# Narrower start-up waits for weights and zero fills in the projection and scan phases

A Trainium2 kernel in raw Bass, reviewed for correctness before it was run.

## The reference

~~~python
import numpy as np
import jax
import jax.numpy as jnp
def _softmax(x, axis=-1):
    return jax.nn.softmax(x, axis=axis)
def _gelu(x):
    return jax.nn.gelu(x, approximate=True)
def _silu(x):
    return jax.nn.silu(x)
def _sigmoid(x):
    return jax.nn.sigmoid(x)
def _layernorm(x, axis=-1, eps=1e-05):
    m = jnp.mean(x, axis=axis, keepdims=True)
    v = jnp.var(x, axis=axis, keepdims=True)
    return (x - m) / jnp.sqrt(v + eps)
def _scatter_add(tgt, idx, src, axis=0):
    return tgt.at[idx].add(src)
def _segment_sum(src, seg, n):
    return jax.ops.segment_sum(src, seg, n)
kernel_name = 'mk_seq_postln_d2_jaxref_r4_781a82'
def setup_inputs(seed: int=0):
    np.random.seed(seed)
    _w = jnp.asarray
    def _L0_attn_setup():
        import jax, jax.numpy as jnp
        import numpy as np
        from jax import lax
        DIM, D_STATE, D_CONV, NUM_HEADS, EXPAND = (256, 128, 4, 1, 2)
        D_INNER = EXPAND * DIM
        BATCH, SEQ = (4, 1024)
        def _silu(v):
            return v * jax.nn.sigmoid(v)
        key = jax.random.key(seed)
        ks = jax.random.split(key, 7)
        s = 0.02
        return {'x': jax.random.normal(ks[0], (BATCH, SEQ, DIM), jnp.float32), 'in_proj_w': jax.random.normal(ks[1], (2 * D_INNER, DIM), jnp.float32) * s, 'conv_w': jax.random.normal(ks[2], (D_INNER, 1, D_CONV), jnp.float32) * s, 'conv_b': jnp.zeros((D_INNER,), jnp.float32), 'x_proj_w': jax.random.normal(ks[3], (2 * D_STATE + NUM_HEADS, D_INNER), jnp.float32) * s, 'dt_proj_w': jax.random.normal(ks[4], (D_INNER, NUM_HEADS), jnp.float32) * s, 'dt_proj_b': jnp.zeros((D_INNER,), jnp.float32), 'A_log': jnp.tile(jnp.log(jnp.arange(1, D_STATE + 1, dtype=jnp.float32)), (NUM_HEADS, 1)), 'norm_w': jnp.ones((D_INNER,), jnp.float32), 'out_proj_w': jax.random.normal(ks[5], (DIM, D_INNER), jnp.float32) * s}
    _L0_attn_in = _L0_attn_setup()
    def _L0_ffn_setup():
        import jax, jax.numpy as jnp
        import numpy as np
        D_IN, D_HID = (256, 1024)
        def _ternary(key, shape):
            return jax.random.randint(key, shape, -1, 2).astype(jnp.float32)
        def _tlin(x, w, s):
            return jnp.einsum('bsi,oi->bso', x, w) * s
        key = jax.random.key(seed)
        ks = jax.random.split(key, 12)
        inv = lambda fan: 1.0 / np.sqrt(fan).astype(np.float32)
        return {'x': jax.random.normal(ks[0], (4, 512, D_IN), dtype=jnp.float32), 'w1_w': _ternary(ks[1], (D_HID, D_IN)), 'w1_s': jax.random.uniform(ks[2], (D_HID,), dtype=jnp.float32) * inv(D_IN), 'w2_w': _ternary(ks[3], (D_HID, D_IN)), 'w2_s': jax.random.uniform(ks[4], (D_HID,), dtype=jnp.float32) * inv(D_IN), 'h1_w': _ternary(ks[5], (D_HID, D_HID)), 'h1_s': jax.random.uniform(ks[6], (D_HID,), dtype=jnp.float32) * inv(D_HID), 'h2_w': _ternary(ks[7], (D_HID, D_HID)), 'h2_s': jax.random.uniform(ks[8], (D_HID,), dtype=jnp.float32) * inv(D_HID), 'w3_w': _ternary(ks[9], (D_IN, D_HID)), 'w3_s': jax.random.uniform(ks[10], (D_IN,), dtype=jnp.float32) * inv(D_HID)}
    _L0_ffn_in = _L0_ffn_setup()
    def _L1_attn_setup():
        import jax, jax.numpy as jnp
        import numpy as np
        FP32_EPS = 1.1920929e-07
        def rms_norm(x):
            return x * jax.lax.rsqrt(jnp.mean(x * x, axis=-1, keepdims=True) + FP32_EPS)
        key = jax.random.key(seed)
        k1, k2, k3, k4 = jax.random.split(key, 4)
        n_embd, n_qkv = (256, 256)
        B, T = (4, 2048)
        def casted_init(k, out_f, in_f):
            s = 3.0 ** 0.5 * in_f ** (-0.5)
            return jax.random.uniform(k, (out_f, in_f), jnp.float32, -s, s)
        return {'x': jax.random.normal(k1, (B, T, n_embd), jnp.float32), 'w_qkv': casted_init(k2, 3 * n_qkv, n_embd), 'w_swiglu': casted_init(k3, 2 * n_embd, n_qkv), 'w_out': casted_init(k4, n_embd, n_embd)}
    _L1_attn_in = _L1_attn_setup()
    def _L1_ffn_setup():
        import jax, jax.numpy as jnp
        import numpy as np
        E = 8
        K = 2
        D = 256
        key = jax.random.key(seed)
        k0, k1, k2, k3 = jax.random.split(key, 4)
        x = jax.random.normal(k0, (2, 512, D), dtype=jnp.float32)
        gate_w = jax.random.normal(k1, (D, E), dtype=jnp.float32) * 0.02
        fc_w = jax.random.normal(k2, (E, D, 4 * D), dtype=jnp.float32) * 0.02
        proj_w = jax.random.normal(k3, (E, 4 * D, D), dtype=jnp.float32) * 0.02
        return {'x': x, 'gate_w': gate_w, 'fc_w': fc_w, 'proj_w': proj_w}
    _L1_ffn_in = _L1_ffn_setup()
    _d = {'L0_attn_x': _L0_attn_in['x'], 'L0_attn_in_proj_w': _L0_attn_in['in_proj_w'], 'L0_attn_conv_w': _L0_attn_in['conv_w'], 'L0_attn_conv_b': _L0_attn_in['conv_b'], 'L0_attn_x_proj_w': _L0_attn_in['x_proj_w'], 'L0_attn_dt_proj_w': _L0_attn_in['dt_proj_w'], 'L0_attn_dt_proj_b': _L0_attn_in['dt_proj_b'], 'L0_attn_A_log': _L0_attn_in['A_log'], 'L0_attn_norm_w': _L0_attn_in['norm_w'], 'L0_attn_out_proj_w': _L0_attn_in['out_proj_w'], 'L0_ffn_w1_w': _L0_ffn_in['w1_w'], 'L0_ffn_w1_s': _L0_ffn_in['w1_s'], 'L0_ffn_w2_w': _L0_ffn_in['w2_w'], 'L0_ffn_w2_s': _L0_ffn_in['w2_s'], 'L0_ffn_h1_w': _L0_ffn_in['h1_w'], 'L0_ffn_h1_s': _L0_ffn_in['h1_s'], 'L0_ffn_h2_w': _L0_ffn_in['h2_w'], 'L0_ffn_h2_s': _L0_ffn_in['h2_s'], 'L0_ffn_w3_w': _L0_ffn_in['w3_w'], 'L0_ffn_w3_s': _L0_ffn_in['w3_s'], 'L1_attn_w_qkv': _L1_attn_in['w_qkv'], 'L1_attn_w_swiglu': _L1_attn_in['w_swiglu'], 'L1_attn_w_out': _L1_attn_in['w_out'], 'L1_ffn_gate_w': _L1_ffn_in['gate_w'], 'L1_ffn_fc_w': _L1_ffn_in['fc_w'], 'L1_ffn_proj_w': _L1_ffn_in['proj_w']}
    _x0 = _d['L0_attn_x']
    _d['L0_attn_x'] = jax.random.normal(jax.random.fold_in(jax.random.key(seed), 1), (8, 512, 256), dtype=_x0.dtype)
    del _x0
    return _d
def reference(L0_attn_x, L0_attn_in_proj_w, L0_attn_conv_w, L0_attn_conv_b, L0_attn_x_proj_w, L0_attn_dt_proj_w, L0_attn_dt_proj_b, L0_attn_A_log, L0_attn_norm_w, L0_attn_out_proj_w, L0_ffn_w1_w, L0_ffn_w1_s, L0_ffn_w2_w, L0_ffn_w2_s, L0_ffn_h1_w, L0_ffn_h1_s, L0_ffn_h2_w, L0_ffn_h2_s, L0_ffn_w3_w, L0_ffn_w3_s, L1_attn_w_qkv, L1_attn_w_swiglu, L1_attn_w_out, L1_ffn_gate_w, L1_ffn_fc_w, L1_ffn_proj_w):
    def _L0_attn_ref(x, in_proj_w, conv_w, conv_b, x_proj_w, dt_proj_w, dt_proj_b, A_log, norm_w, out_proj_w):
        import jax, jax.numpy as jnp
        import numpy as np
        from jax import lax
        DIM, D_STATE, D_CONV, NUM_HEADS, EXPAND = (256, 128, 4, 1, 2)
        D_INNER = EXPAND * DIM
        BATCH, SEQ = (4, 1024)
        def _silu(v):
            return v * jax.nn.sigmoid(v)
        batch, seq, dim = x.shape
        d_inner = conv_w.shape[0]
        d_conv = conv_w.shape[2]
        num_heads, d_state = A_log.shape
        xz = jnp.einsum('btd,ed->bte', x, in_proj_w)
        x_inner, z = jnp.split(xz, 2, axis=-1)
        x_nch = jnp.transpose(x_inner, (0, 2, 1))
        x_conv = lax.conv_general_dilated(x_nch, conv_w, window_strides=(1,), padding=[(d_conv - 1, 0)], dimension_numbers=('NCH', 'OIH', 'NCH'), feature_group_count=d_inner)
        x_conv = jnp.transpose(x_conv, (0, 2, 1)) + conv_b
        x_conv = _silu(x_conv)
        x_dbl = jnp.einsum('btd,ed->bte', x_conv, x_proj_w)
        dt = x_dbl[..., :num_heads]
        Bm = x_dbl[..., num_heads:num_heads + d_state]
        Cm = x_dbl[..., num_heads + d_state:]
        dt = jax.nn.softplus(jnp.einsum('bth,dh->btd', dt, dt_proj_w) + dt_proj_b)
        A = -jnp.exp(A_log)
        A_mean = jnp.mean(A, axis=0)
        def step(h, inp):
            u_t, dt_t, B_t, C_t = inp
            dA = jnp.exp(dt_t[:, :, None] * A_mean)
            dB = dt_t[:, :, None] * B_t[:, None, :]
            h = dA * h + dB * u_t[:, :, None]
            y_t = jnp.einsum('bds,bs->bd', h, C_t)
            return (h, y_t)
        xs = (jnp.transpose(x_conv, (1, 0, 2)), jnp.transpose(dt, (1, 0, 2)), jnp.transpose(Bm, (1, 0, 2)), jnp.transpose(Cm, (1, 0, 2)))
        h0 = jnp.zeros((batch, d_inner, d_state), x.dtype)
        _, ys = lax.scan(step, h0, xs)
        y = jnp.transpose(ys, (1, 0, 2))
        eps = jnp.finfo(y.dtype).eps
        y = y * lax.rsqrt(jnp.mean(jnp.square(y), axis=-1, keepdims=True) + eps) * norm_w
        y = y * _silu(z)
        return jnp.einsum('btd,od->bto', y, out_proj_w)
    def _L0_ffn_ref(x, w1_w, w1_s, w2_w, w2_s, h1_w, h1_s, h2_w, h2_s, w3_w, w3_s):
        import jax, jax.numpy as jnp
        import numpy as np
        D_IN, D_HID = (256, 1024)
        def _ternary(key, shape):
            return jax.random.randint(key, shape, -1, 2).astype(jnp.float32)
        def _tlin(x, w, s):
            return jnp.einsum('bsi,oi->bso', x, w) * s
        h = jax.nn.silu(_tlin(x, w1_w, w1_s)) * _tlin(x, w2_w, w2_s)
        h = jax.nn.gelu(_tlin(h, h1_w, h1_s), approximate=False)
        h = jax.nn.gelu(_tlin(h, h2_w, h2_s), approximate=False)
        return _tlin(h, w3_w, w3_s)
    def _L1_attn_ref(x, w_qkv, w_swiglu, w_out):
        import jax, jax.numpy as jnp
        import numpy as np
        FP32_EPS = 1.1920929e-07
        def rms_norm(x):
            return x * jax.lax.rsqrt(jnp.mean(x * x, axis=-1, keepdims=True) + FP32_EPS)
        qkv = jnp.einsum('btd,ed->bte', rms_norm(x), w_qkv)
        q, k, v = jnp.split(qkv, 3, axis=-1)
        q = rms_norm(q)
        k = rms_norm(k)
        w = jnp.exp(k)
        kv = w * v
        w = jnp.cumsum(w, axis=1)
        kv = jnp.cumsum(kv, axis=1)
        y = kv / (w + 1e-06)
        y = jax.nn.sigmoid(q) * y
        uv = jnp.einsum('bte,fe->btf', y, w_swiglu)
        u, g = jnp.split(uv, 2, axis=-1)
        return x + jnp.einsum('btd,ed->bte', u * jax.nn.silu(g), w_out)
    def _L1_ffn_ref(x, gate_w, fc_w, proj_w):
        import jax, jax.numpy as jnp
        import numpy as np
        E = 8
        K = 2
        D = 256
        orig_shape = x.shape
        d = orig_shape[-1]
        xt = x.reshape(-1, d)
        gates = jax.nn.softmax(xt @ gate_w, axis=-1)
        top_v, top_i = jax.lax.top_k(gates, K)
        top_v = top_v / jnp.sum(top_v, axis=-1, keepdims=True)
        h = jnp.einsum('nd,edf->enf', xt, fc_w)
        h = jax.nn.gelu(h, approximate=False)
        eo = jnp.einsum('enf,efd->end', h, proj_w)
        eo_nt = jnp.swapaxes(eo, 0, 1)
        sel = jnp.take_along_axis(eo_nt, top_i[:, :, None], axis=1)
        out = jnp.sum(sel * top_v[:, :, None], axis=1)
        return out.reshape(orig_shape)
    x = L0_attn_x
    x = _layernorm(x + _L0_attn_ref(x, L0_attn_in_proj_w, L0_attn_conv_w, L0_attn_conv_b, L0_attn_x_proj_w, L0_attn_dt_proj_w, L0_attn_dt_proj_b, L0_attn_A_log, L0_attn_norm_w, L0_attn_out_proj_w), axis=-1)
    x = _layernorm(x + _L0_ffn_ref(x, L0_ffn_w1_w, L0_ffn_w1_s, L0_ffn_w2_w, L0_ffn_w2_s, L0_ffn_h1_w, L0_ffn_h1_s, L0_ffn_h2_w, L0_ffn_h2_s, L0_ffn_w3_w, L0_ffn_w3_s), axis=-1)
    x = _layernorm(x + _L1_attn_ref(x, L1_attn_w_qkv, L1_attn_w_swiglu, L1_attn_w_out), axis=-1)
    x = _layernorm(x + _L1_ffn_ref(x, L1_ffn_gate_w, L1_ffn_fc_w, L1_ffn_proj_w), axis=-1)
    return x
_drawn_inputs = setup_inputs
def setup_inputs(seed=0):
    import zlib
    import numpy as np
    out = dict(_drawn_inputs(seed))
    spreads = {'L0_attn_conv_b': (0.0, 0.1),
     'L0_attn_dt_proj_b': (0.0, 0.8),
     'L0_attn_norm_w': (1.0, 0.6)}
    factors = {'L0_attn_conv_w': 5.396,
     'L0_attn_dt_proj_w': 8.0,
     'L0_attn_A_log': 8.0,
     'L0_ffn_w1_w': 8.0,
     'L0_ffn_w1_s': 8.0,
     'L0_ffn_w2_w': 8.0,
     'L0_ffn_w2_s': 8.0,
     'L0_ffn_h1_w': 8.0,
     'L0_ffn_h1_s': 8.0,
     'L0_ffn_h2_w': 8.0,
     'L0_ffn_h2_s': 8.0,
     'L0_ffn_w3_w': 8.0,
     'L0_ffn_w3_s': 8.0,
     'L1_attn_w_qkv': 4.914,
     'L1_attn_w_swiglu': 3.786,
     'L1_attn_w_out': 3.838}
    for name, (base, spread) in spreads.items():
        noise = np.random.default_rng([zlib.crc32(name.encode()), seed]).standard_normal(out[name].shape)
        drawn = base * np.exp(spread * noise) if base else spread * noise
        out[name] = jnp.asarray(drawn.astype(out[name].dtype))
    for name, factor in factors.items():
        out[name] = (out[name] * factor).astype(out[name].dtype)
    return out
~~~

## The kernel before

This version passed the check below.

Parts that the change does not touch are left out, as marked.

~~~python
from contextlib import ExitStack
import concourse.bass as bass
from concourse import mybir
import numpy as np
F32 = mybir.dt.float32
BF16 = mybir.dt.bfloat16
U32 = mybir.dt.uint32
ALU = mybir.AluOpType
ACT = mybir.ActivationFunctionType
AX = mybir.AxisListType.X
P = 128
BATCH, SEQ, DIM = 8, 512, 256
INNER = 512
STATE = 128
TAPS = 4
HID = 1024
EXPERTS = 8
TT = SEQ // P
KD = DIM // P
KI = INNER // P
KH = HID // P
PARTS = 3
BLK = 32
BANK = 512
NORMS = 3
TILES = BATCH * TT
JOBS = 2 * BATCH + EXPERTS
RUN = JOBS - 1
LN_EPS = 1e-5
RMS_EPS = 1.1920929e-07
FIRST = 1
def hold(eng, passed):
    eng.sem_inc(passed, 1)
def project_phase(nc, bank, d, used):
    with ExitStack() as ctx:
        def sb(name, shape, dt=F32):
            return ctx.enter_context(nc.sbuf_tensor(name, shape, dt))
        counts = []
        def dma_sem(name):
            used.append(nc.alloc_semaphore(name))
            return used[-1]
        def sem(name):
            counts.append(dma_sem(name))
            return counts[-1]
        wx = sb("p_wx", [P, KD, INNER])
        wbc = sb("p_wbc", [P, KI, 2 * STATE + 1])
        cw = sb("p_cw", [P, KI, TAPS])
        cb = sb("p_cb", [P, KI])
        dtw = sb("p_dtw", [P, INNER])
        dtb = sb("p_dtb", [P, INNER])
        ident = sb("p_ident", [P, P])
        xT = sb("p_xT", [P, KD, SEQ])
        xpad = sb("p_xpad", [P, KI, SEQ + TAPS - 1])
        conv = sb("p_conv", [P, KI, SEQ])
        xc = sb("p_xc", [P, KI, SEQ])
        bc = sb("p_bc", [P, 2, SEQ])
        r = sb("p_r", [P, TT])
        pre = sb("p_pre", [P, TT, INNER])
        mag = sb("p_mag", [P, TT, INNER])
        one = sb("p_one", [P, TT, INNER])
        lnw = sb("p_lnw", [P, TT, INNER])
        val = sb("p_val", [P, 2, TT, INNER])
        rest = sb("p_rest", [P, 2, TT, INNER])
        part = sb("p_part", [P, 2, PARTS, TT, INNER], BF16)
        w_in = dma_sem("p_w_in")
        x_in = dma_sem("p_x_in")
        pad0 = sem("p_pad0")
        xi_ps = sem("p_xi_ps")
        xi_cp = sem("p_xi_cp")
        tap = sem("p_tap")
        xc_ok = sem("p_xc_ok")
        bc_ps = sem("p_bc_ps")
        bc_cp = sem("p_bc_cp")
        bc_free = sem("p_bc_free")
        part_free = sem("p_part_free")
        bc_out = dma_sem("p_bc_out")
        r_ps = sem("p_r_ps")
        r_cp = sem("p_r_cp")
        u_ps = sem("p_u_ps")
        pre_ok = sem("p_pre_ok")
        abs_ok = sem("p_abs_ok")
        exp_ok = sem("p_exp_ok")
        one_ok = sem("p_one_ok")
        ln_ok = sem("p_ln_ok")
        err_ok = sem("p_err_ok")
        log_ok = sem("p_log_ok")
        val_ok = sem("p_val_ok")
        hi_ok = sem("p_hi_ok")
        rest_ok = sem("p_rest_ok")
        mid_ok = sem("p_mid_ok")
        lo_ok = sem("p_lo_ok")
        part_out = dma_sem("p_part_out")
        U0 = 4
        block = ctx.enter_context(nc.Block())
        @block.sync
        def _(sp):
            for q in counts:
                sp.sem_inc(q, FIRST)
            for dst, src in ((wx, "wxT"), (cw, "conv_w"), (cb, "conv_b"), (wbc, "wbcT"),
                             (dtw, "dt_w"), (dtb, "dt_b"), (ident, "ident")):
                sp.dma_start(dst[:], d[src]).then_inc(w_in, 16)
            with sp.Fori(0, BATCH) as s:
                for c in range(2):
                    sp.wait_ge(bc_cp, FIRST + s * 2 + c + 1)
                    sp.dma_start(d["BC"][s * 2 + c], bc[:, c]).then_inc(bc_out, 16)
                sp.wait_ge(bc_out, 16 * 2 * (s + 1))
                sp.sem_inc(bc_free, 1)
                for v in range(2):
                    for c, ok in enumerate((hi_ok, mid_ok, lo_ok)):
                        sp.wait_ge(ok, FIRST + s * 2 + v + 1)
                        hold(sp, pad0)
                        sp.dma_start(d["STEP_SEQ"][v, c, s], part[:, v, c]).then_inc(part_out, 16)
                sp.wait_ge(part_out, 16 * 2 * PARTS * (s + 1))
                sp.sem_inc(part_free, 1)
        @block.gpsimd
        def _(pool):
            pool.dma_start(xT[:], d["xT"][0]).then_inc(x_in, 16)
            def cut(s):
                for v in range(2):
                    pool.wait_ge(mid_ok, FIRST + (s - 1) * 2 + v + 1)
                    pool.wait_ge(hi_ok, FIRST + s * 2 + v + 1)
                    pool.tensor_tensor(rest[:, v], val[:, v], part[:, v, 0], ALU.subtract).then_inc(rest_ok, 1)
                for v in range(2):
                    pool.wait_ge(mid_ok, FIRST + s * 2 + v + 1)
                    pool.wait_ge(rest_ok, FIRST + s * 2 + v + 1)
                    pool.tensor_tensor(part[:, v, 2], rest[:, v], part[:, v, 1], ALU.subtract).then_inc(lo_ok, 1)
            def load(s):
                pool.wait_ge(xi_ps, FIRST + s * KI)
                pool.dma_start(xT[:], d["xT"][s]).then_inc(x_in, 16)
            load(1)
            with pool.Fori(1, BATCH - 1) as s:
                load(s + 1)
                cut(s - 1)
            cut(BATCH - 2)
            cut(BATCH - 1)
        @block.tensor
        def _(pe):
            pe.wait_ge(w_in, 16 * 7)
            def inner(s):
                pe.wait_ge(x_in, 16 * (s + 1))
                pe.wait_ge(xi_cp, FIRST + s * KI)
                for e in range(KI):
                    for k in range(KD):
                        mm = pe.matmul(bank[:, e], wx[:, k, e * P:(e + 1) * P], xT[:, k],
                                       start=(k == 0), stop=(k == KD - 1))
                    mm.then_inc(xi_ps, 1)
            def products(s):
                pe.wait_ge(val_ok, FIRST + s * 2)
                pe.wait_ge(xc_ok, FIRST + (s + 1) * KI)
                for i in range(TT):
                    for k in range(KI):
                        mm = pe.matmul(bank[:, U0 + 2, i:i + 1], xc[:, k, i * P:(i + 1) * P], wbc[:, k, 0:1],
                                       start=(k == 0), stop=(k == KI - 1))
                mm.then_inc(r_ps, 1)
                for c in range(2):
                    for k in range(KI):
                        mm = pe.matmul(bank[:, U0 + c], wbc[:, k, 1 + c * STATE:1 + (c + 1) * STATE],
                                       xc[:, k], start=(k == 0), stop=(k == KI - 1))
                    mm.then_inc(bc_ps, 1)
                for i in (3, 2, 0, 1):
                    if i < 2:
                        pe.wait_ge(bc_cp, FIRST + s * 2 + i + 1)
                    if i == 2:
                        pe.wait_ge(r_cp, FIRST + s + 1)
                    for k in range(KI):
                        mm = pe.transpose(bank[:, U0 + i, k * P:(k + 1) * P], xc[:, k, i * P:(i + 1) * P],
                                          ident[:])
                mm.then_inc(u_ps, 1)
            inner(0)
            with pe.Fori(0, BATCH - 1) as s:
                inner(s + 1)
                products(s)
            products(BATCH - 1)
        @block.scalar
        def _(act):
            def inner(s):
                act.wait_ge(pad0, FIRST + 1)
                act.wait_ge(tap, FIRST + s * KI * TAPS)
                for e in range(KI):
                    act.wait_ge(xi_ps, FIRST + s * KI + e + 1)
                    act.activation(xpad[:, e, TAPS - 1:], bank[:, e], ACT.Copy).then_inc(xi_cp, 1)
            def silu(s):
                act.wait_ge(u_ps, FIRST + s)
                for e in range(KI):
                    act.wait_ge(tap, FIRST + (s * KI + e + 1) * TAPS)
                    act.activation(xc[:, e], conv[:, e], ACT.Silu).then_inc(xc_ok, 1)
            def b_and_c(s):
                act.wait_ge(bc_free, FIRST + s)
                for c in range(2):
                    act.wait_ge(bc_ps, FIRST + s * 2 + c + 1)
                    act.activation(bc[:, c], bank[:, U0 + c], ACT.Copy).then_inc(bc_cp, 1)
            def softplus(s):
                act.wait_ge(pre_ok, FIRST + (s + 1) * TT)
                act.wait_ge(log_ok, FIRST + s)
                act.activation(mag[:], pre[:], ACT.Abs).then_inc(abs_ok, 1)
# ... lines 196 to 199 left out
            def first_parts(s):
                act.wait_ge(part_free, FIRST + s)
                for v in range(2):
                    act.wait_ge(val_ok, FIRST + s * 2 + v + 1)
                    act.activation(part[:, v, 0], val[:, v], ACT.Copy).then_inc(hi_ok, 1)
            def second_parts(s):
                for v in range(2):
                    act.wait_ge(rest_ok, FIRST + s * 2 + v + 1)
                    act.activation(part[:, v, 1], rest[:, v], ACT.Copy).then_inc(mid_ok, 1)
            inner(0)
            silu(0)
            b_and_c(0)
            with act.Fori(1, BATCH) as s:
                inner(s)
                softplus(s - 1)
                silu(s)
                first_parts(s - 1)
                b_and_c(s)
                second_parts(s - 1)
            softplus(BATCH - 1)
            first_parts(BATCH - 1)
            second_parts(BATCH - 1)
        @block.vector
        def _(dve):
            dve.memset(xpad[:, :, 0:TAPS - 1], 0.0).then_inc(pad0, 1)
            dve.wait_ge(w_in, 16 * 7)
            dve.wait_ge(pad0, FIRST + 1)
            def taps(s, e):
                if e == 0:
                    dve.wait_ge(xc_ok, FIRST + s * KI)
                dve.wait_ge(xi_cp, FIRST + s * KI + e + 1)
                for t in range(TAPS):
                    if t == 0:
                        dve.tensor_scalar(conv[:, e], xpad[:, e, 0:SEQ], cw[:, e, 0:1], cb[:, e:e + 1],
                                          ALU.mult, ALU.add).then_inc(tap, 1)
                    else:
                        dve.wait_ge(tap, FIRST + (s * KI + e) * TAPS + t)
                        dve.scalar_tensor_tensor(out=conv[:, e], in0=xpad[:, e, t:t + SEQ],
                                                 scalar=cw[:, e, t:t + 1], in1=conv[:, e],
                                                 op0=ALU.mult, op1=ALU.add).then_inc(tap, 1)
            def column(s):
                dve.wait_ge(r_ps, FIRST + s + 1)
                dve.tensor_copy(r[:, :], bank[:, U0 + 2, 0:TT]).then_inc(r_cp, 1)
            def argument(s):
                dve.wait_ge(r_cp, FIRST + s + 1)
                for i in range(TT):
                    dve.scalar_tensor_tensor(out=pre[:, i], in0=dtw[:], scalar=r[:, i:i + 1], in1=dtb[:],
                                             op0=ALU.mult, op1=ALU.add).then_inc(pre_ok, 1)
            def one_more(s):
                dve.wait_ge(exp_ok, FIRST + s + 1)
                dve.wait_ge(err_ok, FIRST + s)
# ... lines 251 to 283 left out
LANES = 4
TEAMS = BATCH // LANES
GROUP = 4
CHUNKS = BLK // GROUP
UNITS = LANES * BLK
READS = LANES * CHUNKS
HALVES = 2
TURNS = SEQ // (HALVES * BLK)
POOL_COLS = 352
DT_BANKS, V_BANKS, Y_BANKS = 2, 4, LANES // 2
A_SLOTS = 8
H_SLOTS = 2 * LANES * GROUP
CREDIT = HALVES * UNITS
AHEAD = 2
STORES = Y_BANKS * GROUP
COPY_AT = (12, 19)
STORE_AT = tuple(range(24, 24 + 12 * STORES, 12))
def scan_phase(nc, bank, d, used):
    with ExitStack() as ctx:
        def sb(name, shape, dt=F32):
            return ctx.enter_context(nc.sbuf_tensor(name, shape, dt))
        def sem(name):
            used.append(nc.alloc_semaphore(name))
            return used[-1]
        pick = sb("s_pick", [P, BLK, P], BF16)
        a_log = sb("s_a_log", [P, 1])
        a_neg = sb("s_a_neg", [P, 2])
        step = sb("s_step", [P, HALVES, LANES, 2, INNER], BF16)
        bcol = sb("s_bcol", [P, HALVES, LANES, BLK])
        ccol = sb("s_ccol", [P, HALVES, LANES, BLK])
        cdiag = sb("s_cdiag", [P, HALVES, LANES, GROUP, CHUNKS, 32])
        decay = sb("s_decay", [P, A_SLOTS, INNER])
        kept = sb("s_kept", [P, LANES, INNER])
        h = sb("s_h", [P, H_SLOTS, INNER])
        y = sb("s_y", [P, Y_BANKS, INNER])
        w_in = sem("s_w_in")
        zeroed = sem("s_zeroed")
        a_ok = sem("s_a_ok")
        in_blk = [sem(f"s_in_blk{k}") for k in range(HALVES)]
        diag_ok = sem("s_diag_ok")
        dt_ps = sem("s_dt_ps")
        v_ps = sem("s_v_ps")
        decay_ok = sem("s_decay_ok")
        pool_kept = sem("s_pool_kept")
        dve_kept = sem("s_dve_kept")
        h_ok = sem("s_h_ok")
        h_zero = sem("s_h_zero")
        read_ok = sem("s_read_ok")
        y_cp = sem("s_y_cp")
        y_out = sem("s_y_out")
        filled = sem("s_filled")
        passed = sem("s_passed")
        sp_passed = sem("s_sp_passed")
        block = ctx.enter_context(nc.Block())
        DT0, V0, Y0 = 0, DT_BANKS, DT_BANKS + V_BANKS
        IN_ONE = LANES * (2 * PARTS + 2) * 16
        def turns(team, it):
            return team * TURNS + it
        @block.sync
        def _(sp):
            sp.dma_start(pick[:], d["pick"]).then_inc(w_in, 16)
            sp.dma_start(a_log[:], d["A_log"]).then_inc(w_in, 16)
            with sp.Fori(0, TEAMS) as team:
                with sp.Fori(0, TURNS) as it:
                    n = turns(team, it)
                    for k in range(HALVES):
                        sp.wait_ge(h_ok, n * (HALVES * UNITS) + CREDIT + (k + 1 - HALVES) * UNITS)
                        hold(sp, sp_passed)
                        sp.wait_ge(diag_ok, n * (HALVES * LANES) + CREDIT + (k + 1 - HALVES) * LANES)
                        hold(sp, sp_passed)
                        for b in range(LANES):
                            s = team * LANES + b
                            for v in range(2):
                                for c in range(PARTS):
                                    sp.dma_start(step[c * BLK:(c + 1) * BLK, k, b, v],
                                                 d["STEP_BLK"][v, c, s * (SEQ // BLK) + it * HALVES + k]
                                                 ).then_inc(in_blk[k], 16)
                            for c, dst in ((0, bcol), (1, ccol)):
                                sp.dma_start(dst[:, k, b],
                                             d["BC"][s * 2 + c, :, bass.ds((it * HALVES + k) * BLK, BLK)]
                                             ).then_inc(in_blk[k], 16)
        @block.tensor
        def _(pe):
            pe.sem_inc(read_ok, CREDIT - LANES)
            pe.wait_ge(w_in, 32)
            pe.wait_ge(zeroed, 3)
            for j in range(Y_BANKS):
                for q in range(GROUP):
                    pe.matmul(bank[q * 32:(q + 1) * 32, Y0 + j], cdiag[:, 0, 0, q, 0], h[:, 0],
                              start=True, stop=False)
            def read_out(n, g, b):
                k, c = g // CHUNKS % HALVES, g % CHUNKS
                pe.wait_ge(h_ok, n * (HALVES * UNITS) + CREDIT + (g + 1) * GROUP * LANES - LANES + b + 1)
                if c == 0:
                    pe.wait_ge(diag_ok, (n * HALVES + k) * LANES + CREDIT + b + 1)
                if c == 0 and b % 2 == 0:
                    pe.wait_ge(y_cp, (n * HALVES + k) * Y_BANKS + CREDIT + b // 2 + 1)
                for q in range(GROUP):
                    slot = ((g * GROUP + q) * LANES + b) % H_SLOTS
                    mm = pe.matmul(bank[q * 32:(q + 1) * 32, Y0 + b // 2], cdiag[:, k, b, q, c],
                                   h[:, slot], start=(c == 0 and b % 2 == 0),
                                   stop=(c == CHUNKS - 1 and b % 2 == 1))
                mm.then_inc(read_ok, 1)
            with pe.Fori(0, TEAMS) as team:
                with pe.Fori(0, TURNS) as it:
                    n = turns(team, it)
                    u0 = n * (HALVES * UNITS)
                    def broadcast_dt(u):
                        k, t, b = u // UNITS, u % UNITS // LANES, u % LANES
                        if u % UNITS == 0:
                            pe.wait_ge(in_blk[k], (n + 1) * IN_ONE)
                        pe.wait_ge(decay_ok, u0 + CREDIT + u + 1 - DT_BANKS)
                        pe.matmul(bank[:, DT0 + u % DT_BANKS], pick[:, t], step[:, k, b, 0],
                                  start=True, stop=True).then_inc(dt_ps, 1)
                    for u in range(AHEAD):
                        broadcast_dt(u)
                    for u in range(HALVES * UNITS):
# ... lines 401 to 403 left out
                        pe.wait_ge(h_ok, u0 + CREDIT + u + 1 - V_BANKS)
                        pe.matmul(bank[:, V0 + u % V_BANKS], pick[:, t], step[:, k, b, 1],
                                  start=True, stop=True).then_inc(v_ps, 1)
                        if b == LANES - 1:
                            g = k * CHUNKS + t // GROUP
                            if g:
                                read_out(n, g - 1, t % GROUP)
                            elif t == 0:
                                for q in range(LANES):
# ... lines 413 to 416 left out
        def _(act):
# ... lines 418 to 420 left out
            act.wait_ge(y_out, 16)
            act.wait_ge(w_in, 32)
            act.activation(a_neg[:, 0:1], a_log[:], ACT.Exp).then_inc(a_ok, 1)
            act.wait_ge(a_ok, 1)
            act.activation(a_neg[:, 1:2], a_neg[:, 0:1], ACT.Copy, scale=-1.0).then_inc(a_ok, 1)
            act.wait_ge(a_ok, 2)
            def y_copy(m, j):
                act.wait_ge(read_ok, m * READS + CREDIT - (LANES - 2 * j - 2))
                act.wait_ge(y_out, m * (STORES * 16) + 16)
                act.activation(y[:, j], bank[:, Y0 + j], ACT.Copy).then_inc(y_cp, 1)
            def y_store(m, i):
                j, q = i // GROUP, i % GROUP
                act.wait_ge(y_cp, m * Y_BANKS + CREDIT + j + 1)
                act.dma_start(d["Y_BLK"][m, j, q], y[q * 32:q * 32 + 2 * CHUNKS, j]).then_inc(y_out, 16)
# ... lines 435 to 437 left out
                    u0 = n * (HALVES * UNITS)
                    for u in range(HALVES * UNITS):
                        act.wait_ge(dt_ps, u0 + u + 1)
                        act.wait_ge(pool_kept, u0 + CREDIT + u + 1 - A_SLOTS)
                        act.wait_ge(dve_kept, u0 + CREDIT + u + 1 - A_SLOTS)
                        act.activation(decay[:, u % A_SLOTS], bank[:, DT0 + u % DT_BANKS], ACT.Exp,
                                       scale=a_neg[:, 1:2]).then_inc(decay_ok, 1)
                        k, late = u // UNITS, u % UNITS
                        if late in COPY_AT:
                            y_copy(n * HALVES + k, COPY_AT.index(late))
                        if late in STORE_AT:
                            y_store(n * HALVES + k, STORE_AT.index(late))
            last = TEAMS * TURNS * HALVES
            for j in range(Y_BANKS):
                y_copy(last, j)
            for i in range(STORES):
                y_store(last, i)
            act.wait_ge(y_out, 16 + (last + 1) * STORES * 16)
        def kept_waits(eng, team, u0, u):
            eng.wait_ge(decay_ok, u0 + CREDIT + u + 1)
            eng.wait_ge(h_ok, u0 + CREDIT + u + 1 - LANES)
            if u < LANES:
                eng.wait_ge(h_zero, (team + 1) * LANES)
        @block.gpsimd
        def _(pool):
            pool.memset(step[PARTS * BLK:], 0.0).then_inc(zeroed, 1)
            for i in range(JOBS * SEQ // (BATCH * SEQ)):
                pool.dma_start(d["SLOTS_FILL"][i], d["x_rows"]).then_inc(filled, 16)
            pool.sem_inc(pool_kept, CREDIT)
            pool.sem_inc(diag_ok, CREDIT)
            with pool.Fori(0, TEAMS) as team:
                with pool.Fori(0, TURNS) as it:
                    n = turns(team, it)
                    u0 = n * (HALVES * UNITS)
                    def diagonals(k):
                        pool.wait_ge(in_blk[k], (n + 1) * IN_ONE)
                        pool.wait_ge(zeroed, 3)
                        pool.wait_ge(read_ok, (n * HALVES + k + 1 - HALVES) * READS + CREDIT)
                        for b in range(LANES):
                            flat = cdiag[:, k, b].rearrange("p q c m -> p q (c m)")
                            first = b % 2 * CHUNKS
                            hold(pool, passed)
                            pool.tensor_copy(flat[:, :, first:first + 33 * (CHUNKS - 1) + 1:33],
                                             ccol[:, k, b].rearrange("p (c q) -> p q c", q=GROUP)
                                             ).then_inc(diag_ok, 1)
                    for u in range(HALVES * UNITS):
                        if u % UNITS == LANES:
                            diagonals(u // UNITS)
                        kept_waits(pool, team, u0, u)
                        pool.tensor_tensor(kept[:, u % LANES, 0:POOL_COLS], decay[:, u % A_SLOTS, 0:POOL_COLS],
                                           h[:, (u - LANES) % H_SLOTS, 0:POOL_COLS], ALU.mult).then_inc(pool_kept, 1)
            pool.wait_ge(filled, 16 * (JOBS * SEQ // (BATCH * SEQ)))
        @block.vector
        def _(dve):
            dve.memset(cdiag[:], 0.0).then_inc(zeroed, 1)
            dve.memset(h[:], 0.0).then_inc(zeroed, 1)
            dve.sem_inc(dve_kept, CREDIT)
            dve.sem_inc(h_ok, CREDIT)
            with dve.Fori(0, TEAMS) as team:
                dve.wait_ge(read_ok, team * (TURNS * HALVES * READS) + CREDIT)
                for b in range(LANES):
                    dve.memset(h[:, H_SLOTS - LANES + b], 0.0).then_inc(h_zero, 1)
                with dve.Fori(0, TURNS) as it:
                    n = turns(team, it)
                    u0 = n * (HALVES * UNITS)
                    def keep(u):
                        kept_waits(dve, team, u0, u)
                        dve.tensor_tensor(kept[:, u % LANES, POOL_COLS:], decay[:, u % A_SLOTS, POOL_COLS:],
                                          h[:, (u - LANES) % H_SLOTS, POOL_COLS:], ALU.mult).then_inc(dve_kept, 1)
                    keep(0)
                    for u in range(HALVES * UNITS):
                        k, t, b = u // UNITS, u % UNITS // LANES, u % LANES
                        if u + 1 < HALVES * UNITS:
                            keep(u + 1)
                        dve.wait_ge(pool_kept, u0 + CREDIT + u + 1)
                        dve.wait_ge(dve_kept, u0 + CREDIT + u + 1)
                        dve.wait_ge(v_ps, u0 + u + 1)
                        if u % (GROUP * LANES) == b:
                            dve.wait_ge(read_ok, n * (HALVES * READS) + CREDIT
                                        + (u // (GROUP * LANES) - 2) * LANES + b + 1)
                        if u % UNITS == 0:
                            dve.wait_ge(in_blk[k], (n + 1) * IN_ONE)
                        dve.scalar_tensor_tensor(out=h[:, u % H_SLOTS], in0=bank[:, V0 + u % V_BANKS],
                                                 scalar=bcol[:, k, b, t:t + 1], in1=kept[:, b],
                                                 op0=ALU.mult, op1=ALU.add).then_inc(h_ok, 1)
def mix_phase(nc, bank, d):
    with ExitStack() as ctx:
        def sb(name, shape, dt=F32):
            return ctx.enter_context(nc.sbuf_tensor(name, shape, dt))
        def sem(name):
            return ctx.enter_context(nc.semaphore(name))
# ... lines 529 to 555 left out
        DMA_SEMS = "y_in x_in xT_in out_dma".split()
        COUNTS = """const_ok z_ps z_ok sq rs_ln rs_ok g1 g_ok gT_ps gT_ok o_ps xt_ps xt_a xt_v res_ok
# ... lines 558 to 560 left out
        PER_NORM = "pre st_ok mv_ok ln_l ln_ok lnx".split()
# ... lines 562 to 564 left out
        WEIGHTS = {"gate": ("wz", "norm_w", "ident", "wo"), "mlp_in": ("w1", "w2", "s1", "s2"),
                   "mlp_1": ("h1", "sh1"), "mlp_2": ("h2", "sh2", "w3", "s3"), "attn": ("qkv", "swi", "wout")}
        w_in = {stage: sem("m_w_" + stage) for stage in WEIGHTS}
        def weights_in(eng, stage):
            eng.wait_ge(w_in[stage], 16 * len(WEIGHTS[stage]))
        def gated(s):
            return BATCH if isinstance(s, int) and s == BATCH - 1 else s + 2
        @block.sync
        def _(sp):
# ... lines 574 to 576 left out
            def load(s):
                sp.wait_ge(S("o_ps"), FIRST + s * TT)
                if s >= 2:
                    sp.wait_ge(S("at_ps"), FIRST + (s - 1) * TT)
                for k in range(P // BLK):
                    sp.dma_start(yt[k * BLK:(k + 1) * BLK], d["Y_SEQ"][s // LANES, s % LANES, k]
                                 ).then_inc(S("y_in"), 16)
                sp.wait_ge(S("lnx", 0), FIRST + s * TT)
# ... lines 585 to 590 left out
            for k in WEIGHTS["gate"]:
                sp.dma_start(w[k][:], d[k]).then_inc(w_in["gate"], 16)
            load(0)
            load(1)
# ... lines 595 to 599 left out
        def _(pool):
# ... lines 601 to 603 left out
            for stage in list(WEIGHTS)[1:]:
                for k in WEIGHTS[stage]:
                    pool.dma_start(w[k][:], d[k]).then_inc(w_in[stage], 16)
            def keep(s):
                pool.wait_ge(S("lnx", 0), FIRST + (s + 1) * TT)
# ... lines 609 to 617 left out
        def _(pe):
            def product(dst, lhs, rhs, n):
                for k in range(n):
                    mm = pe.matmul(dst, lhs(k), rhs(k), start=(k == 0), stop=(k == n - 1))
                return mm
            def half(first, i):
                return bank[:, first + i // 2, i % 2 * DIM:(i % 2 + 1) * DIM]
            def turn(src, ready, s, first):
                for i in range(TT):
                    pe.wait_ge(ready, FIRST + s * TT + i + 1)
                    for k in range(KD):
                        mm = pe.transpose(bank[:, first + k, i * P:(i + 1) * P],
                                          src[:, i, k * P:(k + 1) * P], w["ident"][:])
                return mm
            def z(s, attended):
# ... lines 633 to 765 left out
            body(BATCH - 1, True, False)
            for step in (turn_attended, q_and_k, k_and_v, q_turned, swiglu, attended):
                step(BATCH - 1)
        @block.scalar
        def _(act):
            act.wait_ge(S("const_ok"), FIRST + 2)
            def inverse_root(dst, src, scale, eps, ln_sem, ok_sem, n):
                act.activation(dst, src, ACT.Ln, bias=eps, scale=scale).then_inc(ln_sem, 1)
                act.wait_ge(ln_sem, FIRST + n + 1)
                act.activation(dst, dst, ACT.Exp, scale=-0.5).then_inc(ok_sem, 1)
            def norm(s, m):
                act.wait_ge(S("mv_ok", m), FIRST + (s + 1) * TT)
                inverse_root(rstd[:, m], mv[:, m, :, 1], 1.0, eps_ln, S("ln_l", m), S("ln_ok", m), s)
            def mean_square(s):
                act.wait_ge(S("y_in"), 16 * (P // BLK) * (s + 1))
                for i in range(TT):
                    act.activation(gT[:, i], yt[:, i], ACT.Square, accum_out=sm[:, i:i + 1]).then_inc(S("sq"), 1)
# ... lines 783 to 888 left out
            norm(BATCH - 1, 1)
            for step in (mean_square_x, attended_out, mean_square_qk, exp_k, exp_q, silu_g):
                step(BATCH - 1)
            norm(BATCH - 1, 2)
        @block.vector
        def _(dve):
            def statistics(s, m, src):
                for i in range(TT):
                    dve.wait_ge(S("pre", m), FIRST + s * TT + i + 1)
                    dve.bn_stats(st[:, m, i], src[:, i]).then_inc(S("st_ok", m), 1)
                for i in range(TT):
                    dve.wait_ge(S("st_ok", m), FIRST + s * TT + i + 1)
                    hold(dve, S("passed"))
                    dve.bn_aggr(mv[:, m, i], st[:, m, i]).then_inc(S("mv_ok", m), 1)
            def normed(s, m, src, dst):
                dve.wait_ge(S("mv_ok", m), FIRST + (s + 1) * TT)
                dve.wait_ge(S("ln_ok", m), FIRST + s + 1)
                for i in range(TT):
                    dve.tensor_scalar(dst[:, i], src[:, i], mv[:, m, i, 0:1], rstd[:, m, i:i + 1],
                                      ALU.subtract, ALU.mult).then_inc(S("lnx", m), 1)
            def gate(s):
# ... lines 910 to 1041 left out
            normed(last, 1, x2, x2)
            for step in (to_unit, attended_out, unit_qk, attend, swiglu, add_attended):
                step(last)
LEAD = 4
def expert_phase(nc, bank, d, out):
    with ExitStack() as ctx:
        def sb(name, shape, dt=F32):
            return ctx.enter_context(nc.sbuf_tensor(name, shape, dt))
        def sem(name):
            return ctx.enter_context(nc.semaphore(name))
# ... lines 1052 to 1080 left out
        eps = sb("e_eps", [P, 1])
        w_in = sem("e_w_in")
        x_in = [sem(f"e_x_in{s}") for s in range(BATCH)]
        turn_ps, turn_a, turn_v, lg_ps = sem("e_turn_ps"), sem("e_turn_a"), sem("e_turn_v"), sem("e_lg_ps")
# ... lines 1085 to 1101 left out
        NW = len(names)
# ... lines 1103 to 1105 left out
        def _(sp):
            for k in names:
                sp.dma_start(w[k][:], d[k]).then_inc(w_in, 16)
            for s in range(BATCH):
                sp.dma_start(x[:, s * TT:(s + 1) * TT], d["MIXED"][s]).then_inc(x_in[s], 16)
# ... lines 1111 to 1166 left out
        def _(pe):
            for q in (T_ps, up_ps, down_ps):
                pe.sem_inc(q, LEAD)
            def product(dst, lhs, rhs, n):
                for k in range(n):
                    mm = pe.matmul(dst, lhs(k), rhs(k), start=(k == 0), stop=(k == n - 1))
                return mm
            def logits(s):
# ... lines 1175 to 1180 left out
                mm.then_inc(lg_ps, 1)
            pe.wait_ge(w_in, 16 * NW)
            for s in range(BATCH):
                pe.wait_ge(x_in[s], 16)
# ... lines 1185 to 1274 left out
        def _(dve):
# ... lines 1276 to 1298 left out
            dve.wait_ge(atf_ok, 1)
            dve.wait_ge(w_in, 16 * NW)
            lane = w["lane"][:].rearrange("p (c e) -> p c e", e=EXPERTS)
            for k in range(2):
# ... lines 1303 to 1395 left out
def block_kernel(nc, d, out):
    with ExitStack() as ctx:
        bank = ctx.enter_context(nc.psum_tensor("bank", [P, 8, BANK], F32))
        step = nc.dram_tensor("step_parts", (2 * PARTS * BATCH * SEQ, INNER), BF16, kind="Internal").ap()
        bcm = nc.dram_tensor("b_and_c", (BATCH * 2 * STATE, SEQ), F32, kind="Internal").ap()
        y = nc.dram_tensor("y_scan", (LANES * BLK + BATCH * SEQ, INNER), F32, kind="Internal").ap()
        d = dict(d)
        d["STEP_BLK"] = step.rearrange("(v c n p) d -> v c n p d", v=2, c=PARTS, p=BLK)
        d["STEP_SEQ"] = step.rearrange("(v c s i p) d -> v c s p i d", v=2, c=PARTS, i=TT, p=P)
        d["BC"] = bcm.rearrange("(n p) t -> n p t", p=P)
        d["Y_BLK"] = y.rearrange("(m j r q) d -> m j q r d", j=Y_BANKS, r=2 * CHUNKS, q=GROUP)
        d["Y_SEQ"] = y[LANES * BLK:].rearrange("(g i k b r) d -> g b k r i d", g=TEAMS, k=P // BLK,
                                               b=LANES, r=BLK)
        mixed = nc.dram_tensor("mixed", (BATCH, P, TT, DIM), F32, kind="Internal").ap()
        slots = nc.dram_tensor("slots", (JOBS * SEQ, DIM), F32, kind="Internal").ap()
        outs = nc.dram_tensor("expert_out", (RUN * SEQ, DIM), F32, kind="Internal").ap()
# ... lines 1412 to 1426 left out
def kernel(**inputs):
# ... lines 1428 to 1436 left out
    x = g["L0_attn_x"]
    w_in = g["L0_attn_in_proj_w"]
    xp = g["L0_attn_x_proj_w"]
    pick = np.zeros((P, BLK, P), np.float32)
    for c in range(PARTS):
        for t in range(BLK):
            pick[c * BLK + t, t] = 1.0
    arrays = {
        "xT": x.transpose(0, 2, 1).reshape(BATCH, KD, P, SEQ).transpose(0, 2, 1, 3),
        "x_tiles": x.reshape(BATCH, TT, P, DIM).transpose(0, 2, 1, 3),
        "wxT": tall(w_in[:INNER].T), "wz": tall(w_in[INNER:].T), "wbcT": tall(xp.T),
        "conv_w": tall(g["L0_attn_conv_w"][:, 0]), "conv_b": col(g["L0_attn_conv_b"]),
        "dt_w": row(g["L0_attn_dt_proj_w"]), "dt_b": row(g["L0_attn_dt_proj_b"]),
# ... lines 1450 to 1459 left out
        "lane": row(np.tile(np.arange(EXPERTS, dtype=np.float32), TILES)),
        "before": np.triu(np.ones((P, P), np.float32), 1), "ones": np.ones((P, P), np.float32),
        "fresh": row(np.tile((np.arange(TILES) > 0).astype(np.float32), EXPERTS)),
# ... lines 1463 to 1467 left out
    for k, a in arrays.items():
        a = np.ascontiguousarray(a)
        feed[f"in_{k}"] = a
        d[k] = nc.dram_tensor(f"in_{k}", a.shape, mybir.dt.from_np(a.dtype), kind="ExternalInput").ap()
    out = nc.dram_tensor("out", (BATCH, P, TT, DIM), F32, kind="ExternalOutput").ap()
# ... lines 1473 to 1476 left out
~~~

## The change

The change lets the first matmuls of two phases start sooner. In the projection phase the input-projection weight gets its own DMA semaphore, so TensorE can run the first sequence's inner projection while the other six weights still load. In the scan phase the clearing of `cdiag` moves from VectorE to GpSimd, and VectorE clears only the upper half of the state ring `h`. The shared zero-fill semaphore is split by engine, and the matmuls that open the Y banks read a slot from the cleared half.

~~~diff
--- before.py
+++ after.py
@@ -61,8 +61,9 @@
         lnw = sb("p_lnw", [P, TT, INNER])
         val = sb("p_val", [P, 2, TT, INNER])
         rest = sb("p_rest", [P, 2, TT, INNER])
         part = sb("p_part", [P, 2, PARTS, TT, INNER], BF16)
+        wx_in = dma_sem("p_wx_in")
         w_in = dma_sem("p_w_in")
         x_in = dma_sem("p_x_in")
         pad0 = sem("p_pad0")
         xi_ps = sem("p_xi_ps")
@@ -97,9 +98,9 @@
             for q in counts:
                 sp.sem_inc(q, FIRST)
             for dst, src in ((wx, "wxT"), (cw, "conv_w"), (cb, "conv_b"), (wbc, "wbcT"),
                              (dtw, "dt_w"), (dtb, "dt_b"), (ident, "ident")):
-                sp.dma_start(dst[:], d[src]).then_inc(w_in, 16)
+                sp.dma_start(dst[:], d[src]).then_inc(wx_in if src == "wxT" else w_in, 16)
             with sp.Fori(0, BATCH) as s:
                 for c in range(2):
                     sp.wait_ge(bc_cp, FIRST + s * 2 + c + 1)
                     sp.dma_start(d["BC"][s * 2 + c], bc[:, c]).then_inc(bc_out, 16)
@@ -134,9 +135,9 @@
             cut(BATCH - 2)
             cut(BATCH - 1)
         @block.tensor
         def _(pe):
-            pe.wait_ge(w_in, 16 * 7)
+            pe.wait_ge(wx_in, 16)
             def inner(s):
                 pe.wait_ge(x_in, 16 * (s + 1))
                 pe.wait_ge(xi_cp, FIRST + s * KI)
                 for e in range(KI):
@@ -166,8 +167,9 @@
                         mm = pe.transpose(bank[:, U0 + i, k * P:(k + 1) * P], xc[:, k, i * P:(i + 1) * P],
                                           ident[:])
                 mm.then_inc(u_ps, 1)
             inner(0)
+            pe.wait_ge(w_in, 16 * 6)
             with pe.Fori(0, BATCH - 1) as s:
                 inner(s + 1)
                 products(s)
             products(BATCH - 1)
@@ -221,9 +223,9 @@
             second_parts(BATCH - 1)
         @block.vector
         def _(dve):
             dve.memset(xpad[:, :, 0:TAPS - 1], 0.0).then_inc(pad0, 1)
-            dve.wait_ge(w_in, 16 * 7)
+            dve.wait_ge(w_in, 16 * 6)
             dve.wait_ge(pad0, FIRST + 1)
             def taps(s, e):
                 if e == 0:
                     dve.wait_ge(xc_ok, FIRST + s * KI)
@@ -316,9 +318,10 @@
         kept = sb("s_kept", [P, LANES, INNER])
         h = sb("s_h", [P, H_SLOTS, INNER])
         y = sb("s_y", [P, Y_BANKS, INNER])
         w_in = sem("s_w_in")
-        zeroed = sem("s_zeroed")
+        rest_zeroed = sem("s_rest_zeroed")
+        h_zeroed = sem("s_h_zeroed")
         a_ok = sem("s_a_ok")
         in_blk = [sem(f"s_in_blk{k}") for k in range(HALVES)]
         diag_ok = sem("s_diag_ok")
         dt_ps = sem("s_dt_ps")
@@ -365,12 +368,13 @@
         @block.tensor
         def _(pe):
             pe.sem_inc(read_ok, CREDIT - LANES)
             pe.wait_ge(w_in, 32)
-            pe.wait_ge(zeroed, 3)
+            pe.wait_ge(rest_zeroed, 2)
+            pe.wait_ge(h_zeroed, 1)
             for j in range(Y_BANKS):
                 for q in range(GROUP):
-                    pe.matmul(bank[q * 32:(q + 1) * 32, Y0 + j], cdiag[:, 0, 0, q, 0], h[:, 0],
+                    pe.matmul(bank[q * 32:(q + 1) * 32, Y0 + j], cdiag[:, 0, 0, q, 0], h[:, H_SLOTS - 1],
                               start=True, stop=False)
             def read_out(n, g, b):
                 k, c = g // CHUNKS % HALVES, g % CHUNKS
                 pe.wait_ge(h_ok, n * (HALVES * UNITS) + CREDIT + (g + 1) * GROUP * LANES - LANES + b + 1)
@@ -459,9 +463,11 @@
             if u < LANES:
                 eng.wait_ge(h_zero, (team + 1) * LANES)
         @block.gpsimd
         def _(pool):
-            pool.memset(step[PARTS * BLK:], 0.0).then_inc(zeroed, 1)
+            pool.memset(step[PARTS * BLK:], 0.0).then_inc(rest_zeroed, 1)
+            pool.wait_ge(rest_zeroed, 1)
+            pool.memset(cdiag[:], 0.0).then_inc(rest_zeroed, 1)
             for i in range(JOBS * SEQ // (BATCH * SEQ)):
                 pool.dma_start(d["SLOTS_FILL"][i], d["x_rows"]).then_inc(filled, 16)
             pool.sem_inc(pool_kept, CREDIT)
             pool.sem_inc(diag_ok, CREDIT)
@@ -470,9 +476,9 @@
                     n = turns(team, it)
                     u0 = n * (HALVES * UNITS)
                     def diagonals(k):
                         pool.wait_ge(in_blk[k], (n + 1) * IN_ONE)
-                        pool.wait_ge(zeroed, 3)
+                        pool.wait_ge(rest_zeroed, 2)
                         pool.wait_ge(read_ok, (n * HALVES + k + 1 - HALVES) * READS + CREDIT)
                         for b in range(LANES):
                             flat = cdiag[:, k, b].rearrange("p q c m -> p q (c m)")
                             first = b % 2 * CHUNKS
@@ -488,10 +494,9 @@
                                            h[:, (u - LANES) % H_SLOTS, 0:POOL_COLS], ALU.mult).then_inc(pool_kept, 1)
             pool.wait_ge(filled, 16 * (JOBS * SEQ // (BATCH * SEQ)))
         @block.vector
         def _(dve):
-            dve.memset(cdiag[:], 0.0).then_inc(zeroed, 1)
-            dve.memset(h[:], 0.0).then_inc(zeroed, 1)
+            dve.memset(h[:, H_SLOTS - LANES * GROUP:], 0.0).then_inc(h_zeroed, 1)
             dve.sem_inc(dve_kept, CREDIT)
             dve.sem_inc(h_ok, CREDIT)
             with dve.Fori(0, TEAMS) as team:
                 dve.wait_ge(read_ok, team * (TURNS * HALVES * READS) + CREDIT)
~~~

## The check

The check is the build for the chip, then a run in the instruction-level simulator with its race detector on. The run must end, and the outputs must be finite and agree with the reference within bounds. The ways it can end:

A. it passes
B. a data race: two accesses to the same memory (SBUF, PSUM or DRAM) that nothing orders, a PSUM bank conflict among them
C. a semaphore race: a wait that different increments can meet, or an increment or clear that is not ordered with a wait and can change what the wait sees
D. deadlock or hang: instructions wait on each other for ever, whether the build finds the cycle, the simulator stops, or the run times out
E. NaN or inf turns up in an output or on the way
F. wrong values: finite, but they differ from the reference by more than the check allows
G. a read of memory that was never written or still holds another tile's data, or an access out of bounds
H. the build refuses the kernel: no space, an operand or instruction that the hardware rules do not allow, or a check of the builder such as low-precision accumulation
I. the chip stops the program with an error

## The review, before the run

**Scan: `h` is half cleared (highest risk).**
- `H_SLOTS` is 2·4·4 = 32, so `h[:, H_SLOTS - LANES * GROUP:]` clears slots 16..31. Slots 0..15 keep whatever the projection left there.
- The opening matmuls now read `h[:, H_SLOTS - 1]`, slot 31, which is cleared.
- The catch-up read-out at t == 0 of the first turn is partly left out. The `read_ok` credit of `CREDIT - LANES` implies that it reads group 15 of turn -1. Its slots are (240 + 4q + b) % 32, which is exactly 16..31.
- The `kept` products at u = 0..3 read slots 28..31, after `h_zero`. At u = 4 they read slot 0, after `h_ok` for u = 0.
- `read_out` of group 0 reads slots 0..15 only after `h_ok` reaches CREDIT + 12 + b + 1. No read reaches an unwritten slot.

**Slot 31: early PE read against the later VectorE memset.**
- `dve.memset(h[:, H_SLOTS - LANES + b], 0.0)` follows a wait for `read_ok` ≥ 256 in team 0.
- `read_ok` starts at 252, so four read-outs must complete. They follow the opening matmuls in TensorE order.
- The two VectorE memsets of slots 28..31 are ordered through PE's `h_zeroed` wait and the same `read_ok`.
- The scan's write at u = 16 + b waits for 252 + b + 1, the read-out of that lane.

**`cdiag`, now cleared by GpSimd.**
- The opening matmuls and the catch-up read-out come after `pe.wait_ge(rest_zeroed, 2)`.
- `diagonals` keeps its own wait for 2 before the copies.
- For k = 0 its `read_ok` threshold is 224, already met by the credit. It still runs at u == LANES, after `decay_ok`, which needs `dt_ps` from matmuls issued after the opening ones.
- For k = 1 the threshold is 256, so the catch-up read-out is finished.

**`step[96:128]`.** `rest_zeroed` ≥ 2 includes this memset, and PE takes that wait before any `pick` matmul. SP writes only partitions 0..95.

**Semaphore counts.**
- `rest_zeroed` is raised only by GpSimd, and `pool.wait_ge(rest_zeroed, 1)` separates its two increments. No wait can be met by a different increment.
- `h_zeroed` has one increment and one wait.
- `dve.sem_inc(h_ok, CREDIT)` may run before the `h` memset finishes, but PE already holds the `h_zeroed` wait.

**Projection weights.**
- Seven DMAs split into one on `wx_in` (16) and six on `w_in` (96), which matches `16 * 6` on both PE and VectorE.
- `inner(0)` reads only `wx` and `xT`. `wbc` and `ident` first appear in `products`, after the new wait. VectorE's visible code reads `cw`, `cb`, `dtw` and `dtb`, not `wx`.
- The `FIRST` credits precede the weight DMAs in SP order, so `wx_in` still orders them before PE.
- ACT may now fill `xpad` before VectorE has all its weights. It still waits for `pad0`, and its columns from 3 on are disjoint from the pad.

**Hang.** GpSimd's memsets wait on nobody. PE waits on GpSimd and VectorE before any loop, and neither waits on PE before its own signal. SP starts from credits that do not need PE. No cycle appears.

**Phase boundary.** By declaration order, `cdiag` lies over the projection's `conv`, `xc`, `bc` and `pre`. The old VectorE memset of `h` likewise covered `part`, which SP stored, so the earlier version already needed a barrier at block exit. GpSimd inherits that barrier.

**Build.** GpSimd may memset SBUF. `cdiag[:]` is contiguous, and VectorE accepted the same access pattern. Two more semaphores bring these phases to 49 of the 256 on the core, of which some are reserved; the later phases' counts are not fully shown.

**Numerics.** No arithmetic changes. The opening product is still zero times zero.

**Least trust.** The half clear of `h` depends on the catch-up read-out touching only slots 16..31, and its call is in left-out lines. A left-out use of `zeroed`, or a wait for all seven weights, would also break the change; nothing shown suggests either.

A 93%, B 2%, C 1%, D 1%, E 0.5%, F 0.5%, G 1%, H 0.5%, I 0.5%.

Forecast: A.

## The result

The version passed the check.

## An earlier try

An earlier version of this change failed with a semaphore race:

~~~text
SemaphoreRace: Pool (I-5355) waits for semaphore $101 s_zeroed >= 1, which can be met by Pool (I-5353) (incremented it to 1) and also by DVE (I-6718) (incremented it to 2): on hardware the wait may pass after either.
~~~

From that version to this one:

~~~diff
--- before.py
+++ after.py
@@ -313,19 +313,20 @@
         step = sb("s_step", [P, HALVES, LANES, 2, INNER], BF16)
         bcol = sb("s_bcol", [P, HALVES, LANES, BLK])
         ccol = sb("s_ccol", [P, HALVES, LANES, BLK])
         cdiag = sb("s_cdiag", [P, HALVES, LANES, GROUP, CHUNKS, 32])
         decay = sb("s_decay", [P, A_SLOTS, INNER])
         kept = sb("s_kept", [P, LANES, INNER])
         h = sb("s_h", [P, H_SLOTS, INNER])
         y = sb("s_y", [P, Y_BANKS, INNER])
         w_in = sem("s_w_in")
-        zeroed = sem("s_zeroed")
+        rest_zeroed = sem("s_rest_zeroed")
+        h_zeroed = sem("s_h_zeroed")
         a_ok = sem("s_a_ok")
         in_blk = [sem(f"s_in_blk{k}") for k in range(HALVES)]
         diag_ok = sem("s_diag_ok")
         dt_ps = sem("s_dt_ps")
         v_ps = sem("s_v_ps")
         decay_ok = sem("s_decay_ok")
         pool_kept = sem("s_pool_kept")
         dve_kept = sem("s_dve_kept")
         h_ok = sem("s_h_ok")
@@ -362,19 +363,20 @@
                                                  ).then_inc(in_blk[k], 16)
                             for c, dst in ((0, bcol), (1, ccol)):
                                 sp.dma_start(dst[:, k, b],
                                              d["BC"][s * 2 + c, :, bass.ds((it * HALVES + k) * BLK, BLK)]
                                              ).then_inc(in_blk[k], 16)
         @block.tensor
         def _(pe):
             pe.sem_inc(read_ok, CREDIT - LANES)
             pe.wait_ge(w_in, 32)
-            pe.wait_ge(zeroed, 3)
+            pe.wait_ge(rest_zeroed, 2)
+            pe.wait_ge(h_zeroed, 1)
             for j in range(Y_BANKS):
                 for q in range(GROUP):
                     pe.matmul(bank[q * 32:(q + 1) * 32, Y0 + j], cdiag[:, 0, 0, q, 0], h[:, H_SLOTS - 1],
                               start=True, stop=False)
             def read_out(n, g, b):
                 k, c = g // CHUNKS % HALVES, g % CHUNKS
                 pe.wait_ge(h_ok, n * (HALVES * UNITS) + CREDIT + (g + 1) * GROUP * LANES - LANES + b + 1)
                 if c == 0:
                     pe.wait_ge(diag_ok, (n * HALVES + k) * LANES + CREDIT + b + 1)
@@ -456,50 +458,50 @@
                 y_store(last, i)
             act.wait_ge(y_out, 16 + (last + 1) * STORES * 16)
         def kept_waits(eng, team, u0, u):
             eng.wait_ge(decay_ok, u0 + CREDIT + u + 1)
             eng.wait_ge(h_ok, u0 + CREDIT + u + 1 - LANES)
             if u < LANES:
                 eng.wait_ge(h_zero, (team + 1) * LANES)
         @block.gpsimd
         def _(pool):
-            pool.memset(step[PARTS * BLK:], 0.0).then_inc(zeroed, 1)
-            pool.wait_ge(zeroed, 1)
-            pool.memset(cdiag[:], 0.0).then_inc(zeroed, 1)
+            pool.memset(step[PARTS * BLK:], 0.0).then_inc(rest_zeroed, 1)
+            pool.wait_ge(rest_zeroed, 1)
+            pool.memset(cdiag[:], 0.0).then_inc(rest_zeroed, 1)
             for i in range(JOBS * SEQ // (BATCH * SEQ)):
                 pool.dma_start(d["SLOTS_FILL"][i], d["x_rows"]).then_inc(filled, 16)
             pool.sem_inc(pool_kept, CREDIT)
             pool.sem_inc(diag_ok, CREDIT)
             with pool.Fori(0, TEAMS) as team:
                 with pool.Fori(0, TURNS) as it:
                     n = turns(team, it)
                     u0 = n * (HALVES * UNITS)
                     def diagonals(k):
                         pool.wait_ge(in_blk[k], (n + 1) * IN_ONE)
-                        pool.wait_ge(zeroed, 3)
+                        pool.wait_ge(rest_zeroed, 2)
                         pool.wait_ge(read_ok, (n * HALVES + k + 1 - HALVES) * READS + CREDIT)
                         for b in range(LANES):
                             flat = cdiag[:, k, b].rearrange("p q c m -> p q (c m)")
                             first = b % 2 * CHUNKS
                             hold(pool, passed)
                             pool.tensor_copy(flat[:, :, first:first + 33 * (CHUNKS - 1) + 1:33],
                                              ccol[:, k, b].rearrange("p (c q) -> p q c", q=GROUP)
                                              ).then_inc(diag_ok, 1)
                     for u in range(HALVES * UNITS):
                         if u % UNITS == LANES:
                             diagonals(u // UNITS)
                         kept_waits(pool, team, u0, u)
                         pool.tensor_tensor(kept[:, u % LANES, 0:POOL_COLS], decay[:, u % A_SLOTS, 0:POOL_COLS],
                                            h[:, (u - LANES) % H_SLOTS, 0:POOL_COLS], ALU.mult).then_inc(pool_kept, 1)
             pool.wait_ge(filled, 16 * (JOBS * SEQ // (BATCH * SEQ)))
         @block.vector
         def _(dve):
-            dve.memset(h[:, H_SLOTS - LANES * GROUP:], 0.0).then_inc(zeroed, 1)
+            dve.memset(h[:, H_SLOTS - LANES * GROUP:], 0.0).then_inc(h_zeroed, 1)
             dve.sem_inc(dve_kept, CREDIT)
             dve.sem_inc(h_ok, CREDIT)
             with dve.Fori(0, TEAMS) as team:
                 dve.wait_ge(read_ok, team * (TURNS * HALVES * READS) + CREDIT)
                 for b in range(LANES):
                     dve.memset(h[:, H_SLOTS - LANES + b], 0.0).then_inc(h_zero, 1)
                 with dve.Fori(0, TURNS) as it:
                     n = turns(team, it)
                     u0 = n * (HALVES * UNITS)
~~~

## Which parts matter

Each of these was run through the same check:

- the change without its part at lines 101 to 138 (from `sp.dma_start(dst[:], d[src]).then_inc(w_in, 16)`) of the kernel before: failed with a semaphore race ("SemaphoreRace: DVE (I-519) waits for semaphore $101 p_w_in >= 96, which can be met by SP (I-76) (incremented it to 16), SP (I-77) (incremented it to 32), SP (I-78) (incremented it to 48), SP (I-79) (incremented it to 64), SP (I-80) (incremented it to 80), SP (I-81) (incremented it to 96) and also by SP (I-77) (incremented it to 32), SP (I-78) (incremented it to 48), SP (I-79) (incremented it to 64), SP (I-80) (incremented it to 80), SP (I-81) (incremented it to 96), SP (I-82) (incremented it to 112): on hardware the wait may pass after either.")

## Why

**The clear of `cdiag` and `h` uses two counters.** The earlier try kept one `zeroed` semaphore and placed `pool.wait_ge(zeroed, 1)` between GpSimd's two memsets. VectorE's memset of `h` raised the same semaphore. The simulator reported that the wait "can be met by Pool (I-5353) (incremented it to 1) and also by DVE (I-6718) (incremented it to 2)".

Now only GpSimd raises `rest_zeroed`, so a value of 1 can mean only that the `step` memset is done. VectorE raises `h_zeroed` alone. TensorE takes `pe.wait_ge(rest_zeroed, 2)` and `pe.wait_ge(h_zeroed, 1)`, both full counts.

The kernel before also shared `zeroed` between the two engines, and it passed. All its shown waits asked for 3, the sum of all increments, which a subset cannot reach. The new wait in the middle of the count brought the race. Whether that wait is needed at all was not run.

**The weight DMAs.** Six loads raise `w_in` to 96, and both TensorE and VectorE wait for `16 * 6`. `wx` alone raises `wx_in` to 16. With the part at lines 101 to 138 left out, all seven loads raised `w_in` to 112 while VectorE asked for 96. The run failed because that wait could be met by I-76 to I-81 or by I-77 to I-82. Those two sets leave out the last load or the first. Loads need not finish in order on a chip, so another weight could be the missing one there, such as `cw`, which the first tap reads.

TensorE's new position is sound by reading. `inner(0)` reads only `wx` and `xT`, and `pe.wait_ge(w_in, 16 * 6)` stands before the loop that first uses `wbc` and `ident`.

**Half of `h` is cleared.** `H_SLOTS` is 32, so `h[:, H_SLOTS - LANES * GROUP:]` covers slots 16 to 31.
- The opening matmuls read slot 31.
- The `read_ok` credit starts at 252 of 256, which fits one catch-up read-out of the previous turn's last group. That group's units 240 to 255 fall on slots 16 to 31.
- The first `kept` products read slots 28 to 31 behind `h_zero`.
- In the lines shown, slots 0 to 15 are read only after the scan has written them, through `h_ok`.

Had the opening matmuls kept `h[:, 0]`, they would have read a slot that the scan phase had not yet written (not run). A product with a zero `cdiag` stays zero only if that slot holds finite values.

**VectorE's second memset of slots 28 to 31.** In team 0 it waits for `read_ok` at 256, so four read-outs must finish. They follow the opening matmuls in TensorE's order, and those follow the `h_zeroed` wait. The chain therefore orders both memsets and the read of slot 31.

**GpSimd's copies into `cdiag`.** `diagonals` waits for `rest_zeroed` at 2. For k = 0 in the first turn its `read_ok` threshold is 224, already met by the credit. It runs at u == LANES, after `decay_ok` for the earlier units. That needs `dt_ps` from matmuls issued after the opening ones.

**Not settled.** The halved clear, the move to slot 31 and the move of the `cdiag` memset were not run separately. Their explanation rests on slot arithmetic and the pass of the whole. The call of the catch-up read-out and the code between phases are in lines left out.

## On a chip

No chip run or timing is shown, so neither the time saved by starting `inner(0)` early nor the cost of giving the `cdiag` memset to GpSimd is known. The weight waits should carry over: the Trainium skill's page "DMA: Bandwidth & Descriptors" says a completion semaphore means landed data only at its full count, and 16 for one load and 96 for six are full counts.

## The review in hindsight

The forecast was right. The step that decided the semaphore question was "`rest_zeroed` is raised only by GpSimd, and `pool.wait_ge(rest_zeroed, 1)` separates its two increments. No wait can be met by a different increment." The earlier try failed on just this point, with VectorE as the second engine able to meet the wait.

The weight count was also right: "Seven DMAs split into one on `wx_in` (16) and six on `w_in` (96)". It stopped at a matching sum, though. It did not say why the sum must be exact: a wait for 96 on a counter that reaches 112 can be met by different sets of six loads. The run with that part left out shows it.

The slot arithmetic for `h` closed the uninitialised-read suspicion as far as the shown lines allow. The review named the left-out catch-up call as the place of least trust. No step in it was shown to be wrong, though by declaration order its list of what `cdiag` lies over leaves out `r` and part of `mag`.

## What to carry to other kernels

When work moves between engines or a wait is added, list every increment of that semaphore and every threshold waited for. A wait for the full sum of several engines' increments held here, while a wait for part of that sum on the shared counter was a race. When one DMA gets its own semaphore, change the increment and all thresholds of the old one together; a threshold 16 below the total can let the wait pass with a load still in flight, and on a chip with several unfinished, because each load's 16 arrives in parts.
